# A change to a kernel

A Trainium2 kernel in raw Bass. Each change is traced through the code before it is run; then its result is given, and at the end why.

## The inputs

From the reference program:

~~~python
kernel_name = 'mk_macaron_d2_jaxref_r8_985ae6'
~~~

The reference program's inputs, by name, type and shape:

~~~text
L0_attn_x: float32 [4, 1024, 256]
L0_attn_Wq: float32 [256, 256]
L0_attn_Wk: float32 [256, 256]
L0_attn_Wv: float32 [256, 256]
L0_attn_Wo: float32 [256, 256]
L0_ffn_gate_w: float32 [8, 256]
L0_ffn_w_gate: float32 [8, 128, 256]
L0_ffn_w_up: float32 [8, 128, 256]
L0_ffn_w_down: float32 [8, 256, 128]
L0_ffn_sh_gate: float32 [256, 256]
L0_ffn_sh_up: float32 [256, 256]
L0_ffn_sh_down: float32 [256, 256]
L0_ffn_se_gate_w: float32 [1, 256]
L1_attn_x_proj_w: float32 [96, 256]
L1_attn_dt_proj_w: float32 [256, 64]
L1_attn_dt_proj_b: float32 [256]
L1_attn_A_log: float32 [256, 16]
L1_attn_D: float32 [256]
L1_ffn_down_w: float32 [256, 128]
L1_ffn_down_b: float32 [128]
L1_ffn_up_w: float32 [128, 256]
L1_ffn_up_b: float32 [256]
L1_ffn_router_w: float32 [256, 8]
L1_ffn_router_b: float32 [8]
L1_ffn_shared_w1: float32 [128, 128]
L1_ffn_shared_b1: float32 [128]
L1_ffn_shared_w2: float32 [128, 128]
L1_ffn_shared_b2: float32 [128]
L1_ffn_core_w: float32 [256, 256]
L1_ffn_core_b: float32 [256]
L1_ffn_e0_w1: float32 [128, 128]
L1_ffn_e0_b1: float32 [128]
L1_ffn_e0_w2: float32 [128, 128]
L1_ffn_e0_b2: float32 [128]
L1_ffn_e1_w1: float32 [128, 256]
L1_ffn_e1_b1: float32 [256]
L1_ffn_e1_w2: float32 [256, 128]
L1_ffn_e1_b2: float32 [128]
L1_ffn_e2_w1: float32 [128, 384]
L1_ffn_e2_b1: float32 [384]
L1_ffn_e2_w2: float32 [384, 128]
L1_ffn_e2_b2: float32 [128]
L1_ffn_e3_w1: float32 [128, 512]
L1_ffn_e3_b1: float32 [512]
L1_ffn_e3_w2: float32 [512, 128]
L1_ffn_e3_b2: float32 [128]
L1_ffn_e4_w1: float32 [128, 128]
L1_ffn_e4_b1: float32 [128]
L1_ffn_e4_w2: float32 [128, 128]
L1_ffn_e4_b2: float32 [128]
L1_ffn_e5_w1: float32 [128, 256]
L1_ffn_e5_b1: float32 [256]
L1_ffn_e5_w2: float32 [256, 128]
L1_ffn_e5_b2: float32 [128]
L1_ffn_e6_w1: float32 [128, 384]
L1_ffn_e6_b1: float32 [384]
L1_ffn_e6_w2: float32 [384, 128]
L1_ffn_e6_b2: float32 [128]
L1_ffn_e7_w1: float32 [128, 512]
L1_ffn_e7_b1: float32 [512]
L1_ffn_e7_w2: float32 [512, 128]
L1_ffn_e7_b2: float32 [128]
~~~

## The kernel

This version passes the check below. Parts that the changes do not touch are left out, as marked.

~~~python
from contextlib import ExitStack
import numpy as np
import concourse.bass as bass
from concourse import mybir
ALU = mybir.AluOpType
ACT = mybir.ActivationFunctionType
AX = mybir.AxisListType
F32 = mybir.dt.float32
BF16 = mybir.dt.bfloat16
U32 = mybir.dt.uint32
P = 128
B, T, D = 4, 1024, 256
KD = D // P
TOKENS = B * T
TILES = TOKENS // P
CH = 512
CT = CH // P
CHUNKS = TOKENS // CH
# ... lines 19 to 24 left out
TILE_EXPERT = [e for e in range(E1) for _ in range(HID1[e] // P)]
HT1 = len(TILE_EXPERT)
HEADS, DH = 16, 16
GH = 4
HG = HEADS // GH
# ... lines 30 to 35 stand in the diff
    dve.tensor_tensor(rest, whole, part1, ALU.subtract).then_inc(sem, 1)
    dve.wait_ge(sem, base + 2)
    dve.tensor_copy(part2, rest).then_inc(sem, 1)
    dve.wait_ge(sem, base + 3)
    dve.tensor_tensor(rest2, rest, part2, ALU.subtract).then_inc(sem, 1)
    dve.wait_ge(sem, base + 4)
    return dve.tensor_copy(part3, rest2)
def ffn_moe(nc, tag, x, w, const):
    with ExitStack() as ctx:
        ctx.enter_context(nc.cleanup_on_exit())
        def sb(name, shape, dt=F32):
            return ctx.enter_context(nc.sbuf_tensor(f"{tag}_{name}", shape, dt))
        def psum(name, shape, dt=F32):
            return ctx.enter_context(nc.psum_tensor(f"{tag}_{name}", shape, dt))
        def sem(name):
            return nc.alloc_semaphore(f"{tag}_{name}")
        xn = sb("xn", [P, CT, D])
# ... lines 53 to 77 left out
        misc = psum("misc", [P, CH])
# ... lines 79 to 99 left out
        NORM, CHOOSE, WEIGH = 3, 7, 7
        STEPS = NORM + CHOOSE + WEIGH
# ... lines 102 to 105 left out
        def _(dve):
            def norm_stats(c):
# ... lines 108 to 110 left out
                dve.wait_ge(chain, c * STEPS + 1)
                dve.sem_inc(chain, 1)
# ... lines 113 to 115 left out
                dve.wait_ge(chain, c * STEPS + 3)
# ... lines 117 to 124 left out
            def choose(c):
                base = c * STEPS + NORM
                dve.wait_ge(s_R, c + 1)
                dve.tensor_copy(scores[:, :, :], misc[:, 0:CT * G0].rearrange("p (t g) -> p t g", t=CT)).then_inc(s_Rc, 1)
                dve.wait_ge(s_Rc, c + 1)
                dve.sem_inc(chain, 1)
# ... lines 131 to 134 left out
                dve.sem_inc(chain, 1)
# ... lines 136 to 143 left out
                for k in range(2):
                    dve.tensor_tensor(hit[:, k, :, :], const["iota"][:, :].rearrange("p (a e) -> p a e", a=1).broadcast_to([P, CT, E0]),
                                      at[:, :, k:k + 1].broadcast_to([P, CT, E0]), ALU.is_equal).then_inc(chain, 1)
# ... lines 147 to 193 left out
            dve.sem_inc(s_prod, 2)
            dve.sem_inc(s_hid, 1)
            dve.sem_inc(s_acc, 1)
# ... lines 197 to 212 left out
        def _(act):
            def keep_half(c, par, k):
                act.wait_ge(s_T, c * KD + k + 1)
                act.activation(xnT[:, par, k, :], misc[:, :], ACT.Copy).then_inc(s_Tc, 1)
# ... lines 217 to 219 left out
            def keep_gates(c, par):
                act.wait_ge(s_GT, c + 1)
                act.activation(gT[:, par, :], misc_bf, ACT.Copy).then_inc(s_gT, 1)
# ... lines 223 to 241 left out
            act.sem_inc(s_silu, 2)
# ... lines 243 to 253 left out
        def _(pe):
# ... lines 255 to 315 left out
            pe.sem_inc(s_down, 2)
# ... lines 317 to 326 left out
def ffn_gelu(nc, tag, x, w, const):
    with ExitStack() as ctx:
        ctx.enter_context(nc.cleanup_on_exit())
        def sb(name, shape, dt=F32):
            return ctx.enter_context(nc.sbuf_tensor(f"{tag}_{name}", shape, dt))
        def psum(name, shape, dt=F32):
            return ctx.enter_context(nc.psum_tensor(f"{tag}_{name}", shape, dt))
        def sem(name):
            return nc.alloc_semaphore(f"{tag}_{name}")
# ... lines 336 to 377 left out
        misc = psum("misc", [P, CH])
# ... lines 379 to 410 left out
        NORM, CHOOSE, PICK, WEIGH = 3, 4, 9, 7
        STEPS = NORM + CHOOSE + PICK + WEIGH
# ... lines 413 to 420 left out
        def _(dve):
            def constants():
# ... lines 423 to 431 left out
                dve.tensor_tensor(every[:, :], misc[:, 0:1], b2_all[:, :], ALU.add).then_inc(s_everyd, 1)
            def norm_stats(c):
# ... lines 434 to 436 left out
                dve.wait_ge(chain, c * STEPS + 1)
                dve.sem_inc(chain, 1)
# ... lines 439 to 441 left out
                dve.wait_ge(chain, c * STEPS + 3)
# ... lines 443 to 450 left out
            def choose(c):
# ... lines 452 to 459 left out
                dve.sem_inc(chain, 1)
# ... lines 461 to 465 left out
                dve.sem_inc(chain, 1)
            def pick(c):
# ... lines 468 to 476 left out
                dve.sem_inc(chain, 1)
# ... lines 478 to 523 left out
            def add(c):
                dve.wait_ge(s_end, c + 2)
                for t in range(0, CT, 2):
                    here = x[:, tiles(c, t, 2), :]
# ... lines 528 to 531 left out
                for t in range(0, CT, 2):
                    here = x[:, tiles(c, t, 2), :]
# ... lines 534 to 556 left out
            dve.sem_inc(s_hid, 3)
            dve.sem_inc(s_mixed, 2)
            dve.sem_inc(s_add, 1)
# ... lines 560 to 578 left out
        def _(act):
            def keep_half(c, k):
                act.wait_ge(s_T, c * KD + k + 1)
                act.wait_ge(s_h, c)
                act.activation(xnT[:, k, :], misc[:, :], ACT.Copy).then_inc(s_Tc, 1)
# ... lines 584 to 590 left out
            def h_in(c, par):
                act.wait_ge(s_h, c + 1)
                act.activation(gelu_h[:, par, :], misc[:, :], ACT.Gelu, bias=w["down_b"][:, 0:1]).then_inc(s_gh, 1)
# ... lines 594 to 599 left out
            def keep_gates(c):
                act.wait_ge(s_GT, c + 1)
                act.activation(gT[:, :], misc_bf, ACT.Copy).then_inc(s_gT, 1)
            def keep_spread(c, par, e):
                act.wait_ge(s_G, c * E1 + e + 1)
                act.activation(gate_bc[:, par, e, :], misc[:, :], ACT.Copy).then_inc(s_Gc, 1)
            def unit(c, u):
# ... lines 607 to 609 left out
                act.activation(act_out[:, u % 3, :], u_ps[:, u % 3, :], ACT.Gelu, bias=w["b1"][:, u:u + 1]).then_inc(s_gelu, 1)
# ... lines 611 to 634 left out
            act.sem_inc(s_gelu, 3)
# ... lines 636 to 652 left out
        def _(pe):
# ... lines 654 to 687 left out
            def spread(c, e):
# ... lines 689 to 692 left out
                pe.matmul(misc[:, :], const["pick_gate1"][:, e, :], gT[:, :], start=True, stop=True).then_inc(s_G, 1)
# ... lines 694 to 743 left out
            pe.sem_inc(s_down, 3)
            pe.sem_inc(s_end, 1)
# ... lines 746 to 753 left out
            for u in range(3):
                up(0, 0, u)
            with pe.Fori(0, CHUNKS - 2, 2) as c:
                chunk(c, 0)
# ... lines 758 to 764 stand in the diff
            return ctx.enter_context(nc.sbuf_tensor(f"{tag}_{name}", shape, dt))
        def psum(name, shape, dt=F32):
            return ctx.enter_context(nc.psum_tensor(f"{tag}_{name}", shape, dt))
        def sem(name):
            return nc.alloc_semaphore(f"{tag}_{name}")
        xn = sb("xn", [P, CT, D])
# ... lines 771 to 776 left out
        parts = sb("parts", [P, 2, 3, CH], BF16)
        v_pad = sb("v_pad", [P, CT, HEADS, 2 * DH])
        half = psum("half", [P, 2, CH])
        qk = psum("qk", [P, 4, CH])
        v_ps = psum("v", [P, 2, 2, D])
# ... lines 782 to 795 left out
        s_st = [sem("parts_stored_even"), sem("parts_stored_odd")]
        s_vst = sem("v_stored")
        TQ = 4
        def tiles(c, t, n=1):
            return slice(c * CT + t, c * CT + t + n) if isinstance(c, int) else bass.ds(c * CT + t, n)
        block = ctx.enter_context(nc.Block())
        @block.vector
        def _(dve):
            def chunk(c):
# ... lines 805 to 808 left out
                dve.sem_inc(s_mv, 1)
# ... lines 810 to 820 left out
                for m in range(TQ):
                    b = m % 2
                    dve.wait_ge(s_p1, c * TQ + m + 1)
                    dve.tensor_tensor(rest[:, b, 0, :], qk[:, m, :], parts[:, b, 0, :], ALU.subtract).then_inc(chain, 1)
                    dve.wait_ge(chain, c * TQ * 3 + 3 * m + 1)
                    dve.tensor_copy(parts[:, b, 1, :], rest[:, b, 0, :]).then_inc(chain, 1)
                    dve.wait_ge(chain, c * TQ * 3 + 3 * m + 2)
                    dve.tensor_tensor(rest[:, b, 1, :], rest[:, b, 0, :], parts[:, b, 1, :], ALU.subtract).then_inc(chain, 1)
                    dve.wait_ge(chain, c * TQ * 3 + 3 * m + 3)
                    dve.tensor_copy(parts[:, b, 2, :], rest[:, b, 1, :]).then_inc(s_parts, 1)
# ... lines 831 to 834 left out
        def _(pool):
            pool.memset(v_pad[:, :, :, :], 0.0).then_inc(s_pads, 1)
            pool.wait_ge(s_pads, 1)
            pool.memset(v_pad[:, :, :, DH:DH + 1], 1.0).then_inc(s_pads, 1)
# ... lines 839 to 845 left out
        def _(act):
            act.wait_ge(s_pads, 2)
            def chunk(c):
                for k in range(KD):
                    act.wait_ge(s_T, c * KD + k + 1)
                    act.wait_ge(s_v, 2 * c)
# ... lines 852 to 858 stand in the diff
                    act.wait_ge(s_v, 2 * c + r + 1)
                    act.activation(v_pad[:, 2 * r:2 * r + 2, :, 0:DH],
                                   v_ps[:, r, :, :].rearrange("p a (h d) -> p a h d", d=DH), ACT.Copy).then_inc(s_pad, 1)
            chunk(0)
# ... lines 863 to 865 left out
        def _(pe):
            def chunk(c):
                pe.wait_ge(s_xn, c + 1)
                for k in range(KD):
                    pe.wait_ge(s_Tc, c * KD)
                    for t in range(CT):
                        last = pe.transpose(half[:, k, t * P:(t + 1) * P], xn[:, t, k * P:(k + 1) * P], const["ident"][:, :])
# ... lines 873 to 891 left out
                chunk(c)
        @block.sync
        def _(sp):
            rows = v_rows.rearrange("(n p) f -> p n f", p=P)
# ... lines 896 to 904 stand in the diff
            chunk(0)
# ... lines 906 to 919 stand in the diff
            return ctx.enter_context(nc.sbuf_tensor(f"{tag}_{name}", shape, dt))
        def psum(name, shape, dt=F32):
            return ctx.enter_context(nc.psum_tensor(f"{tag}_{name}", shape, dt))
        def sem(name):
            return nc.alloc_semaphore(f"{tag}_{name}")
        STEPS = B * HG
        HALF = 512
        qs = [sb(f"q_stack{i}", [QK_ROWS + M_ROWS, GH, T], BF16) for i in range(2)]
        ks = [sb(f"k_stack{i}", [QK_ROWS + M_ROWS, GH, T], BF16) for i in range(2)]
        vg = [sb(f"v_group{i}", [P, BT, P]) for i in range(2)]
        probs = sb("probs", [P, 2, GH, T])
        max_of = sb("max_of", [P, 2, GH, BT])
        max_half = sb("max_half", [P, GH * BT])
        row_max = sb("row_max", [P, GH * BT])
        m_rest = sb("m_rest", [P, 2, GH * BT])
# ... lines 935 to 941 stand in the diff
        inv = sb("inv", [P, BT, GH])
        inv_wide = sb("inv_wide", [P, BT, GH, P // GH])
        out_n = sb("out_n", [P, T])
        a_ps = psum("a", [P, 2, HALF])
        b_ps = psum("b", [P, 3, HALF])
        o_ps = psum("o", [P, T])
        misc = psum("misc", [P, HALF])
        misc_bf = misc[0:M_ROWS * GH * BT, 0:P // 2].bitcast(BF16)
        A_TILE = [[(h, lo, min(lo + HALF, P * (i + 1))) for h in range(GH) for lo in range(0, P * (i + 1), HALF)]
                  for i in range(BT)]
        A_UNITS = [(i, *u) for i in range(BT) for u in A_TILE[i]]
        B_UNITS = {j: [(h, lo, (lo // HALF + 1) * HALF) for lo in ([P * j, HALF] if j < BT // 2 else [P * j])
                       for h in range(GH)] for j in range(BT)}
# ... lines 955 to 966 stand in the diff
        s_Ac = sem("a_scores_used")
        chain = sem("dve_steps")
        s_mp = sem("max_parts_ready")
        s_m = [sem("max_rows_even"), sem("max_rows_odd")]
        s_B = sem("b_scores_ready")
        s_exp = sem("b_scores_used")
        s_pv = sem("tile_multiplied")
        s_mo = sem("masked_out_ready")
        s_sum = sem("out_sum_ready")
        s_fill = sem("misc_filled")
        s_used = sem("misc_used")
# ... lines 978 to 980 left out
        def present(it):
            if not isinstance(it, int):
                return list(ORDER)
            return [k for k in ORDER if not (it == 0 and k in BEFORE) and not (it == STEPS - 1 and k == MAXT)
                    and not (it == STEPS and k not in BEFORE)]
        def task(it, k):
            if isinstance(it, int):
                return 1 + sum(len(present(n)) for n in range(it)) + present(it).index(k)
            return it * len(ORDER) - len(BEFORE) + 1 + k
# ... lines 990 to 1006 stand in the diff
        def _(sp):
# ... lines 1008 to 1021 stand in the diff
                    sp.dma_start(qs[par][QK_ROWS + j:QK_ROWS + j + 1, :, :].rearrange("a h t -> a (h t)"),
# ... lines 1023 to 1040 stand in the diff
            with sp.Fori(1, STEPS // 2 - 1) as pair:
                it = pair * 2
                step(it, 0)
                step(it + 1, 1)
            step(STEPS - 2, 0, load_next=False)
        @block.gpsimd
        def _(pool):
            def masked_part(it):
                pool.wait_ge(s_used, task(it, VS1) + 1)
                if not (isinstance(it, int) and it == 0):
                    pool.wait_ge(s_sum, it)
                pool.tensor_tensor(masked_out[:, 0:T - 1], exp_m[:, 0:T - 1], v_masked[:, 0:T - 1], ALU.mult).then_inc(s_mo, 1)
            pool.memset(masked_out[:, T - 1:T], 0.0).then_inc(s_ones, 1)
            masked_part(0)
            masked_part(1)
            with pool.Fori(1, STEPS // 2) as pair:
                it = pair * 2
# ... lines 1058 to 1060 left out
        def _(act):
            def exp_unit(it, j, u):
                h, lo, hi = B_UNITS[j][u]
                n = B_FIRST[j] + u
                if u == 0:
                    act.wait_ge(s_pv, it * BT + j + 1)
                act.wait_ge(s_B, it * NB + n + 1)
                act.activation(probs[:, j % 2, h, lo:hi], b_ps[:, n % 3, lo % HALF:(hi - 1) % HALF + 1],
                               ACT.Exp, scale=float(T) ** -0.5).then_inc(s_exp, 1)
            def keep_max(it):
                act.wait_ge(s_fill, before_max(it) + 1)
                if not (isinstance(it, int) and it == 0):
                    act.wait_ge(s_B, (it - 1) * NB + 1)
                act.activation(m_rows[:, :], misc_bf, ACT.Copy).then_inc(s_used, 1)
            def task_of_act(it, k):
                if k in present(it):
                    if k in (EXPM0, EXPM1):
                        c = (k == EXPM1) * HALF
                        act.wait_ge(s_fill, task(it, k) + 1)
                        if k == EXPM0 and not (isinstance(it, int) and it == 0):
                            act.wait_ge(s_mo, it)
# ... lines 1082 to 1092 stand in the diff
                            act.wait_ge(s_on, 2 * (it - 1))
                        act.activation(inv_wide[:, :, :, :].rearrange("p i h d -> p (i h) d"),
                                       inv[:, :, :].rearrange("p i (h a) -> p (i h) a", a=1).broadcast_to([P, BT * GH, P // GH]),
                                       ACT.Copy).then_inc(s_invw, 1)
                    if k == MAXT:
                        keep_max(it + 1)
            def step(it):
                for j in range(BT):
                    for what, u in plan(j):
                        if what == "b":
                            exp_unit(it, j, u)
                        if what == "t":
                            task_of_act(it, u)
            act.sem_inc(s_exp, 3)
            keep_max(0)
            step(0)
            step(1)
            with act.Fori(1, STEPS // 2 - 1) as pair:
                it = pair * 2
                step(it)
                step(it + 1)
            step(STEPS - 2)
            step(STEPS - 1)
            for k in BEFORE:
                task_of_act(STEPS, k)
        @block.vector
        def _(dve):
            def maximum(it, n):
                i, h, lo, hi = A_UNITS[n]
                dve.wait_ge(s_A, it * NA + n + 1)
                dve.tensor_reduce(max_of[:, lo // HALF, h, i:i + 1], a_ps[:, n % 2, 0:hi - lo], AX.X, ALU.max).then_inc(s_Ac, 1)
            M_STEPS = 6
            def finish_maxima(it):
                base = it * M_STEPS
                flat = lambda a: a.rearrange("p h i -> p (h i)")
                dve.wait_ge(s_Ac, it * NA + NA + 2)
# ... lines 1129 to 1134 left out
            def sum_up(it):
                dve.wait_ge(s_pv, it * BT + BT + 2)
                dve.wait_ge(s_mo, it + 1)
                if not (isinstance(it, int) and it == 0):
                    dve.wait_ge(s_on, 2 * it)
                for half in range(2):
                    c = slice(half * HALF, (half + 1) * HALF)
                    last = dve.tensor_tensor(out_sum[:, c], masked_out[:, c], o_ps[:, c], ALU.add)
                last.then_inc(s_sum, 1)
            def task_of_dve(it, k):
                if k in present(it):
                    if k == DEN:
                        dve.wait_ge(s_fill, task(it, k) + 1)
                        dve.reciprocal(inv[:, :, :].rearrange("p i h -> p (i h)"), misc[:, 0:BT * GH]).then_inc(s_inv, 1)
                        dve.wait_ge(s_inv, it)
                        dve.sem_inc(s_used, 1)
                    if k in (INV0, INV1):
                        half = (k == INV1) * 1
                        dve.wait_ge(s_fill, task(it, k) + 1)
                        c = slice(half * HALF, (half + 1) * HALF)
                        dve.tensor_tensor(out_n[:, c], out_sum[:, c], misc[:, :], ALU.mult).then_inc(s_on, 1)
                        dve.wait_ge(s_on, 2 * (it - 1) + half + 1)
                        dve.sem_inc(s_used, 1)
                    if k in (PROJ0, PROJ1, PROJ2, PROJ3):
                        dve.wait_ge(s_fill, task(it, k) + 1)
                        p = [PROJ0, PROJ1, PROJ2, PROJ3].index(k)
# ... lines 1161 to 1175 stand in the diff
                        if what == "t":
                            task_of_dve(it, u)
            dve.memset(max_of[:, :, :, :], -3e38).then_inc(s_ones, 1)
            for i in range(2):
                dve.memset(ks[i][QK_ROWS:QK_ROWS + M_ROWS, :, :], -1.0).then_inc(s_ones, 1)
            dve.sem_inc(s_Ac, 2)
            dve.wait_ge(s_ones, 4)
# ... lines 1183 to 1196 stand in the diff
        @block.tensor
        def _(pe):
# ... lines 1199 to 1205 stand in the diff
                                 ks[par][0:QK_ROWS, h, lo:hi], start=True, stop=True)
                if diagonal:
                    last = pe.matmul(a_ps[:, n % 2, hi - P - lo:hi - lo], const["ident_bf"][:, :], const["hide_right"][:, :],
                                     start=False, stop=True, skip_group_check=True)
                last.then_inc(s_A, 1)
            def score_b(it, par, j, u):
# ... lines 1212 to 1217 stand in the diff
                pe.wait_ge(s_exp, it * NB + n + 1)
                last = pe.matmul(b_ps[:, n % 3, at:at + hi - lo], ks[par][:, h, j * P:(j + 1) * P], qs[par][:, h, lo:hi],
                                 start=True, stop=True)
                if diagonal:
                    last = pe.matmul(b_ps[:, n % 3, at:at + P], const["ident_bf"][:, :], const["hide_below"][:, :],
                                     start=False, stop=True, skip_group_check=True)
                last.then_inc(s_B, 1)
            def values(it, par, j, half, end):
                if j == 0 and half == 0 and not (isinstance(it, int) and it == 0):
                    pe.wait_ge(s_sum, it)
                pe.wait_ge(s_exp, it * NB + B_FIRST[j + 1] + 3)
                for h, lo, hi in B_UNITS[j]:
                    if lo // HALF == half:
                        last = pe.matmul(o_ps[32 * h:32 * h + 32, lo:hi], vg[par][:, j, 32 * h:32 * h + 32],
                                         probs[:, j % 2, h, lo:hi], start=(j == 0),
                                         stop=(j == (BT // 2 - 1 if half == 0 else BT - 1)), skip_group_check=True)
                if end:
                    last.then_inc(s_pv, 1)
            def turn_max(it):
                pe.wait_ge(s_mp, it + 1)
                if not (isinstance(it, int) and it == 0):
                    pe.wait_ge(s_used, before_max(it))
                pe.transpose(misc_bf, m_parts[:, :, :].rearrange("p j n -> p (j n)"), const["ident_bf"][:, :]).then_inc(s_fill, 1)
            def task_of_pe(it, par, k):
                if k == MAXT:
                    if k in present(it):
                        turn_max(it + 1)
                elif k in present(it):
                    pe.wait_ge(s_used, task(it, k))
                    if k == DEN:
                        pe.wait_ge(s_sum, it)
                        for i in range(BT):
                            mm = pe.matmul(misc[:, i * GH:(i + 1) * GH], out_sum[:, i * P:(i + 1) * P], const["pick_den"][:, :],
                                           start=True, stop=True)
                    if k in (INV0, INV1):
                        pe.wait_ge(s_invw, it)
                        for i in range(BT // 2):
                            mm = pe.matmul(misc[:, i * P:(i + 1) * P],
                                           inv_wide[:, (k == INV1) * (BT // 2) + i, :, :].rearrange("p h d -> p (h d)"),
                                           const["ident"][:, :], start=True, stop=True)
                    if k in (PROJ0, PROJ1, PROJ2, PROJ3):
                        pe.wait_ge(s_on, 2 * it)
                        p = [PROJ0, PROJ1, PROJ2, PROJ3].index(k)
                        g = (it - 1) % HG
                        for a in range(2):
                            i = 2 * p + a
                            mm = pe.matmul(misc[:, a * D:(a + 1) * D], out_n[:, i * P:(i + 1) * P],
                                           w["wo"][:, bass.ds(g, 1), :].rearrange("p a d -> p (a d)"), start=True, stop=True)
                    if k in (EXPM0, EXPM1):
                        c = (k == EXPM1) * HALF
                        pe.sem_inc(s_em, 1)
# ... lines 1269 to 1289 stand in the diff
                        if what == "t":
                            task_of_pe(it, par, u)
                values(it, par, BT - 1, 1, end=True)
            pe.sem_inc(s_pv, 2)
            pe.wait_ge(s_ones, 4)
# ... lines 1295 to 1300 stand in the diff
                pe.get_value_cache().nocache = True
# ... lines 1302 to 1309 stand in the diff
    with ExitStack() as ctx:
        ctx.enter_context(nc.cleanup_on_exit())
        def sb(name, shape, dt=F32):
            return ctx.enter_context(nc.sbuf_tensor(f"{tag}_{name}", shape, dt))
        def psum(name, shape, dt=F32):
            return ctx.enter_context(nc.psum_tensor(f"{tag}_{name}", shape, dt))
        def sem(name):
            return nc.alloc_semaphore(f"{tag}_{name}")
# ... lines 1318 to 1321 left out
        xn = sb("xn", [P, CT, D])
# ... lines 1323 to 1347 left out
        misc = [psum(f"misc{i}", [P, CH]) for i in range(3)]
# ... lines 1349 to 1354 left out
        s_fill = sem("misc_filled")
# ... lines 1356 to 1381 left out
        def filled(c, k, last=False):
# ... lines 1383 to 1387 left out
        def used_dve(c, k, last=False):
# ... lines 1389 to 1397 left out
        def _(dve):
            def norm_stats(c):
# ... lines 1400 to 1403 left out
                dve.sem_inc(s_mv, 1)
# ... lines 1405 to 1415 left out
            def split_bc(beside):
                c = chunk_of(beside)
                dve.wait_ge(s_fill, filled(beside, BC))
# ... lines 1419 to 1430 left out
                dve.sem_inc(s_bcp, 1)
            def biased(beside, m):
                c = chunk_of(beside)
                dve.wait_ge(s_fill, filled(beside, DT0 + m))
# ... lines 1435 to 1450 left out
            def slot(c, par, s, last=False):
# ... lines 1452 to 1459 left out
                if par == 0:
                    first = 0.0
                else:
                    dve.wait_ge(s_state, (c - 1) * STATES + s + 1)
                    first = state[:, s:s + 1]
# ... lines 1465 to 1469 left out
                    last = dve.scalar_tensor_tensor(out=y_out[:, m, :], in0=xnT[:, par, m, :], scalar=w["D"][:, m:m + 1],
                                                    in1=y_ps[:, m, :], op0=ALU.mult, op1=ALU.add)
                last.then_inc(s_yout, 1)
            def add(c, last):
                for r in range(2):
                    dve.wait_ge(s_fill, filled(c, OUT0 + r, last))
                    here = x[:, tiles(c, 2 * r, 2), :]
                    b = bank(c, OUT0 + r if not last else r)
                    dve.tensor_tensor(here, b[:, :].rearrange("p (a d) -> p a d", a=2), here, ALU.add).then_inc(s_dve, 1)
# ... lines 1479 to 1497 left out
            dve.sem_inc(s_drive, 2)
            dve.sem_inc(s_h, 4)
            dve.sem_inc(s_yout, 1)
# ... lines 1501 to 1519 left out
        def _(pool):
# ... lines 1521 to 1536 left out
            pool.sem_inc(s_hc, 4)
# ... lines 1538 to 1545 left out
        def _(act):
            def keep(beside, k, out):
                act.wait_ge(s_fill, filled(beside, k))
# ... lines 1549 to 1555 left out
                act.activation(out, src, ACT.Copy).then_inc(s_act, 1)
            def logs(c, m):
# ... lines 1558 to 1560 left out
                act.activation(z_log[:, m, :], z_exp[:, m, :], ACT.Ln, bias=const["one"][:, 0:1]).then_inc(s_log, 1)
            def slot(c, par, s):
                n, m = c * SLOTS + s, s % 2
                if m == 0:
# ... lines 1565 to 1567 left out
                    act.activation(c_bc[:, (s // 2) % 2, :], c_ps[:, :], ACT.Copy).then_inc(s_ck, 1)
# ... lines 1569 to 1587 left out
            act.sem_inc(s_ck, 1)
# ... lines 1589 to 1602 left out
        def _(pe):
            def turn_halves(beside):
# ... lines 1605 to 1608 left out
                for k in range(KD):
                    for t in range(CT):
                        last = pe.transpose(bank(beside, TA + k)[:, t * P:(t + 1) * P], xn[:, t, k * P:(k + 1) * P], const["ident"][:, :])
                    last.then_inc(s_fill, 1)
            def project(beside, par):
# ... lines 1614 to 1616 left out
                last.then_inc(s_fill, 1)
# ... lines 1618 to 1621 left out
                last.then_inc(s_fill, 1)
            def steps(beside):
                pe.wait_ge(s_act, used_act(beside, LOW))
                for m in range(KD):
                    pe.matmul(bank(beside, DT0 + m)[:, :], w["dt_w"][:, m * P:(m + 1) * P], low[:, :], start=True, stop=True).then_inc(s_fill, 1)
            def turn_bc(beside):
# ... lines 1628 to 1631 left out
                last.then_inc(s_fill, 1)
# ... lines 1633 to 1646 left out
            def turn_out(c, last):
                pe.wait_ge(s_yout, c + 2)
                for r in range(2):
                    pe.wait_ge(s_dve, 3 + 5 * c + (3 if not last else 0))
                    b = bank(c, OUT0 + r if not last else r)
                    for a in range(2):
                        for m in range(KD):
                            t = 2 * r + a
                            mm = pe.transpose(b[:, a * D + m * P:a * D + (m + 1) * P], y_out[:, m, t * P:(t + 1) * P], const["ident"][:, :])
                    mm.then_inc(s_fill, 1)
# ... lines 1657 to 1675 left out
            pe.sem_inc(s_y, 4)
# ... lines 1677 to 1688 left out
def build(nc, ins, out, stages):
    with ExitStack() as ctx:
        def keep(names):
            return {n: ctx.enter_context(nc.sbuf_tensor("w_" + n, list(ins[n].shape), ins[n].dtype)) for n in names}
        def load(sp, kept, here):
            for n, t in kept.items():
                sp.dma_start(t[tuple(slice(None) for _ in t.shape)], ins[n]).then_inc(here, 16)
        def weights(kept, prefix):
            return {n[len(prefix):]: t for n, t in kept.items() if n.startswith(prefix)}
# ... lines 1698 to 1704 stand in the diff
        s_late = ctx.enter_context(nc.semaphore("late_inputs_here"))
        s_out = ctx.enter_context(nc.semaphore("outputs_there"))
        with nc.Block() as block:
            @block.sync
            def _(sp):
                x_tiles = ins["x"].rearrange("b (t p) d -> p (b t) d", p=P)
                for c in range(CHUNKS):
                    sp.dma_start(x[:, c * CT:(c + 1) * CT, :], x_tiles[:, c * CT:(c + 1) * CT, :]).then_inc(s_x, 16)
                load(sp, early, s_early)
                sp.wait_ge(s_x, 16 * CHUNKS)
                sp.wait_ge(s_early, 16 * len(early))
        const = dict(early)
        for n, s in enumerate(stages):
# ... lines 1718 to 1725 stand in the diff
                with nc.Block() as block:
                    @block.sync
                    def _(sp):
                        load(sp, second, s_late)
                        sp.wait_ge(s_late, 16 * len(second))
            if s == "scan_mixer":
                scan_mixer(nc, f"a{n}", x, weights(const, "sc_"), const)
            if s == "ffn_gelu":
                ffn_gelu(nc, f"a{n}", x, weights(const, "f1_"), const)
        with nc.Block() as block:
            @block.sync
            def _(sp):
                o_tiles = out.rearrange("b (t p) d -> p (b t) d", p=P)
                for c in range(CHUNKS):
                    sp.dma_start(o_tiles[:, c * CT:(c + 1) * CT, :], x[:, c * CT:(c + 1) * CT, :]).then_inc(s_out, 16)
                sp.wait_ge(s_out, 16 * CHUNKS)
STAGES = ["ffn_moe", "attention", "ffn_moe", "load_second_layer", "ffn_gelu", "scan_mixer", "ffn_gelu"]
def lay_out(inputs):
    a = {k: np.asarray(v) for k, v in inputs.items()}
    bf = mybir.dt.np(BF16)
    rows = lambda m: np.ascontiguousarray(m.reshape(m.shape[0] // P, P, *m.shape[1:]).swapaxes(0, 1))
    g = {"x": a["L0_attn_x"]}
    g["f0_router"] = rows(np.concatenate([a["L0_ffn_gate_w"], a["L0_ffn_se_gate_w"]], 0).T)
    for mine, routed, shared in (("f0_gate", "L0_ffn_w_gate", "L0_ffn_sh_gate"), ("f0_up", "L0_ffn_w_up", "L0_ffn_sh_up")):
        units = np.concatenate([a[routed], a[shared].reshape(2, P, D)], 0)
        g[mine] = np.ascontiguousarray(units.reshape(UNITS0, P, KD, P).transpose(3, 0, 2, 1))
    down = np.concatenate([a["L0_ffn_w_down"].transpose(0, 2, 1), a["L0_ffn_sh_down"].T.reshape(2, P, D)], 0)
    g["f0_down"] = np.ascontiguousarray(down.transpose(1, 0, 2))
    for n in "qkv":
        g["at_w" + n] = rows(a["L0_attn_W" + n])
    wo = np.zeros((HG, GH, 2 * DH, D), np.float32)
    wo[:, :, 0:DH] = a["L0_attn_Wo"].reshape(HG, GH, DH, D)
    g["at_wo"] = np.ascontiguousarray(wo.reshape(HG, P, D).transpose(1, 0, 2))
    cols = lambda v: np.ascontiguousarray(v.reshape(KD, P, *v.shape[1:]).swapaxes(0, 1))
    g["sc_A_log"], g["sc_dt_b"], g["sc_D"] = cols(a["L1_attn_A_log"]), cols(a["L1_attn_dt_proj_b"]), cols(a["L1_attn_D"])
    g["sc_low"] = rows(a["L1_attn_x_proj_w"][0:RANK].T)
    g["sc_bc"] = rows(a["L1_attn_x_proj_w"][RANK:].T)
    g["sc_dt_w"] = np.ascontiguousarray(a["L1_attn_dt_proj_w"].T)
    one = lambda v: np.ascontiguousarray(np.broadcast_to(v[None], (P, v.shape[0])))
    g["f1_router"] = rows(a["L1_ffn_router_w"])
    g["f1_router_b"] = one(a["L1_ffn_router_b"])
    g["f1_down_w"] = rows(a["L1_ffn_down_w"])
    g["f1_down_b"] = a["L1_ffn_down_b"].reshape(P, 1)
    w1 = [a[f"L1_ffn_e{e}_w1"] for e in range(E1)] + [a["L1_ffn_shared_w1"]]
    g["f1_w1"] = np.ascontiguousarray(np.concatenate(w1, 1).reshape(P, HT1 + 1, P))
    b1 = [a[f"L1_ffn_e{e}_b1"] for e in range(E1)] + [a["L1_ffn_shared_b1"]]
    g["f1_b1"] = np.ascontiguousarray(np.concatenate(b1).reshape(HT1 + 1, P).T)
    w2 = [a[f"L1_ffn_e{e}_w2"] for e in range(E1)] + [a["L1_ffn_shared_w2"]]
    g["f1_w2"] = rows(np.concatenate(w2, 0))
    b2 = [a[f"L1_ffn_e{e}_b2"] for e in range(E1)] + [a["L1_ffn_shared_b2"]]
    g["f1_b2"] = np.ascontiguousarray(np.stack(b2, 1))
    g["f1_up_w"], g["f1_core_w"] = a["L1_ffn_up_w"], rows(a["L1_ffn_core_w"])
    g["f1_up_b"], g["f1_core_b"] = one(a["L1_ffn_up_b"]), one(a["L1_ffn_core_b"])
    g["ident"] = np.eye(P, dtype=np.float32)
    g["ident_bf"] = np.eye(P, dtype=bf)
    g["iota"] = np.tile(np.arange(E0, dtype=np.float32), (P, 1))
    g["minus_half"] = np.full((P, 8), -0.5, np.float32)
    g["pick_gate"] = np.ascontiguousarray(
        np.broadcast_to(np.tile(np.eye(G0), (3, 1))[:, :, None], (3 * G0, G0, P)).astype(bf))
# ... lines 1785 to 1796 stand in the diff
    g["one"] = np.ones((P, 1), np.float32)
    g["pick_bc"] = np.ascontiguousarray(
        np.broadcast_to(np.tile(np.eye(2 * STATES), (3, 1))[:, :, None], (6 * STATES, 2 * STATES, P)).astype(bf))
    g["pick_gate1"] = np.ascontiguousarray(
        np.broadcast_to(np.tile(np.eye(E1), (3, 1))[:, :, None], (3 * E1, E1, P)).astype(bf))
    g["cost"] = np.tile(np.float32(1e-7) * np.array([2 * P * h for h in HID1], np.float32), (P, 1))
    return g
def kernel(**inputs):
# ... lines 1805 to 1808 left out
    for name, v in lay_out(inputs).items():
        arrays[f"in_{name}"] = v
        ins[name] = nc.dram_tensor(f"in_{name}", v.shape, mybir.dt.from_np(v.dtype), kind="ExternalInput").ap()
    out = nc.dram_tensor("out_0", (B, T, D), F32, kind="ExternalOutput").ap()
    build(nc, ins, out, STAGES)
    return _run(nc, [arrays], core_ids=[0]).results[0]["out_0"]
~~~

## The check

Each version is built for the chip and then run in the instruction-level simulator with its race detector on. The run must end, and the outputs must be finite and agree with the reference within bounds. A version can fail by a data race, a semaphore race, a deadlock, NaN or inf, wrong values, a read of memory that it has not written, or a refusal by the build. The simulator fills memory that was never written with NaN and refuses most reads of bytes that still belong to an earlier tile.

## Change 1, to the kernel above

~~~diff
--- before.py
+++ after.py
@@ -30,6 +30,11 @@
 BT = T // P
 STATES = 16
 RANK = 64
+Q_PART = [0, 0, 1, 1, 0, 2]
+K_PART = [0, 1, 0, 1, 2, 0]
+QK_ROWS = len(Q_PART) * DH
+M_ROWS = 3
+HIDDEN = -1e30
 def three_parts(dve, sem, base, whole, part1, rest, part2, rest2, part3):
     dve.tensor_copy(part1, whole).then_inc(sem, 1)
     dve.wait_ge(sem, base + 1)
@@ -758,7 +763,7 @@
                 chunk(c + 1, 1)
             chunk(CHUNKS - 2, 0)
             chunk(CHUNKS - 1, 1, last=True)
-def attention_inputs(nc, tag, x, w, const, qk_parts, v_rows):
+def attention_inputs(nc, tag, x, w, const, qk_stacks, v_rows):
     with ExitStack() as ctx:
         ctx.enter_context(nc.cleanup_on_exit())
         def sb(name, shape, dt=F32):
@@ -852,7 +857,7 @@
                     act.activation(xnT[:, k, :], half[:, k, :], ACT.Copy).then_inc(s_Tc, 1)
                 for m in range(TQ):
                     act.wait_ge(s_qk, c * TQ + m + 1)
-                    act.wait_ge(s_st[m % 2], 48 * (2 * c + m // 2))
+                    act.wait_ge(s_st[m % 2], 16 * len(Q_PART) * (2 * c + m // 2))
                     act.activation(parts[:, m % 2, 0, :], qk[:, m, :], ACT.Copy).then_inc(s_p1, 1)
                 act.wait_ge(s_vst, 16 * c)
                 for r in range(2):
@@ -896,9 +901,10 @@
             def chunk(c):
                 for m in range(TQ):
                     sp.wait_ge(s_parts, c * TQ + m + 1)
-                    for j in range(3):
-                        sp.dma_start(qk_parts[m // 2, j, (m % 2) * P:(m % 2 + 1) * P, slice(c * CH, (c + 1) * CH) if isinstance(c, int) else bass.ds(c * CH, CH)],
-                                     parts[:, m % 2, j, :]).then_inc(s_st[m % 2], 16)
+                    heads = slice((m % 2) * P // DH, (m % 2 + 1) * P // DH)
+                    for n, part in enumerate(K_PART if m // 2 else Q_PART):
+                        sp.dma_start(qk_stacks[m // 2, heads, n * DH:(n + 1) * DH, slice(c * CH, (c + 1) * CH) if isinstance(c, int) else bass.ds(c * CH, CH)],
+                                     parts[:, m % 2, part, :]).then_inc(s_st[m % 2], 16)
                 sp.wait_ge(s_pad, 2 * c + 2)
                 sp.dma_start(rows[:, tiles(c, 0, CT), :],
                              v_pad[:, :, :, :].rearrange("p t h d -> p t (h d)")).then_inc(s_vst, 16)
@@ -906,14 +912,9 @@
             with sp.Fori(1, CHUNKS) as c:
                 chunk(c)
             for s in s_st:
-                sp.wait_ge(s, 48 * 2 * CHUNKS)
+                sp.wait_ge(s, 16 * len(Q_PART) * 2 * CHUNKS)
             sp.wait_ge(s_vst, 16 * CHUNKS)
-Q_PART = [0, 0, 1, 1, 0, 2]
-K_PART = [0, 1, 0, 1, 2, 0]
-QK_ROWS = len(Q_PART) * DH
-M_ROWS = 3
-HIDDEN = -1e30
-def attention(nc, tag, x, w, const, qk_parts, v_rows):
+def attention(nc, tag, x, w, const, qk_stacks, v_rows):
     with ExitStack() as ctx:
         ctx.enter_context(nc.cleanup_on_exit())
         def sb(name, shape, dt=F32):
@@ -935,7 +936,6 @@
         m_parts = sb("m_parts", [P, M_ROWS, GH * BT], BF16)
         m_rows = sb("m_rows", [M_ROWS * GH * BT, P], BF16)
         exp_m = sb("exp_m", [P, T])
-        v_later = sb("v_later", [P, BT])
         v_masked = sb("v_masked", [P, T])
         masked_out = sb("masked_out", [P, T])
         out_sum = sb("out_sum", [P, T])
@@ -955,12 +955,16 @@
         NA = len(A_UNITS)
         B_FIRST = [sum(len(B_UNITS[j]) for j in range(n)) for n in range(BT + 1)]
         NB = B_FIRST[BT]
-        A_UNTIL = [0, 12, 22, 30, 38, 43, NA, NA, NA]
-        EXPM0, EXPM1, DEN, LATER, INV0, VS0, INV1, VS1, PROJ0, PROJ1, PROJ2, MAXT, PROJ3 = ORDER = range(13)
+        EARLY = A_UNITS.index((BT // 2, 0, 0, HALF))
+        NEXT = [EARLY, 23, 30, 37, 43, NA, NA, NA, NA]
+        AFTER = [0, 0, 0, 0, 0, 0, 2, 9, EARLY]
+        EXPM0, EXPM1, DEN, VS1, VS0, INV0, INV1, PROJ0, PROJ1, PROJ2, MAXT, PROJ3 = ORDER = range(12)
         BEFORE = (DEN, INV0, INV1, PROJ0, PROJ1, PROJ2, PROJ3)
-        TASKS = [[[EXPM0], [EXPM1]], [[DEN], [LATER]], [[INV0], [VS0]], [[INV1], [VS1]],
-                 [[PROJ0]], [[PROJ1]], [[PROJ2]], [[MAXT, PROJ3]]]
+        TASKS = [[[EXPM0], [EXPM1]], [[DEN], [VS1]], [[VS0], [INV0]], [[INV1], [PROJ0]],
+                 [[PROJ1]], [[PROJ2]], [[MAXT]], [[PROJ3]]]
         s_ld = [sem(f"half{half}_loaded_{par}") for par in ("even", "odd") for half in range(2)]
+        s_ldv = [sem("v_loaded_even"), sem("v_loaded_odd")]
+        s_vm = sem("v_masked_tile_ready")
         s_ones = sem("constants_set")
         s_em = sem("exp_max_begun")
         s_A = sem("a_scores_ready")
@@ -990,17 +994,19 @@
         def before_max(it):
             return 0 if isinstance(it, int) and it == 0 else task(it - 1, MAXT)
         def plan(j):
-            nb, a, n = len(B_UNITS[j]), A_UNTIL[j], A_UNTIL[j + 1] - A_UNTIL[j]
-            halves = [] if j == 0 else sorted({lo // HALF for _, lo, _ in B_UNITS[j - 1]})
+            nb, halves = len(B_UNITS[j]), [] if j == 0 else sorted({lo // HALF for _, lo, _ in B_UNITS[j - 1]})
             order = []
             for u in range(nb):
                 order.append(("b", u))
-                order += [("a", a + k) for k in range(n * u // nb, n * (u + 1) // nb)]
+                for name, until in (("a", NEXT), ("early a", AFTER)):
+                    n = until[j + 1] - until[j]
+                    order += [(name, until[j] + k) for k in range(n * u // nb, n * (u + 1) // nb)]
+                if u % GH == 1:
+                    order += [("t", k) for k in TASKS[j][u // GH]]
                 if u % GH == GH - 1:
                     here = halves if u == nb - 1 else halves[:1]
                     halves = halves[len(here):]
                     order += [("v", (half, half == 1)) for half in here]
-                    order += [("t", k) for k in TASKS[j][u // GH]]
             return order
         block = ctx.enter_context(nc.Block())
         @block.sync
@@ -1008,14 +1014,13 @@
             rows = v_rows.rearrange("(n p) f -> p n f", p=P)
             def load(it, par, half):
                 b, g = it // HG, it % HG
-                c, here = slice(half * HALF, (half + 1) * HALF), s_ld[2 * par + half]
-                for stack, which, order in ((qs, 0, Q_PART), (ks, 1, K_PART)):
-                    for s, part in enumerate(order):
-                        sp.dma_start(stack[par][s * DH:(s + 1) * DH, :, c],
-                                     qk_parts[which, part, bass.ds(g * GH * DH, GH * DH), bass.ds(b * T + half * HALF, HALF)]
-                                     .rearrange("(h d) t -> d h t", d=DH)).then_inc(here, 16)
-                sp.dma_start(vg[par][:, half * (BT // 2):(half + 1) * (BT // 2), :],
-                             rows[:, bass.ds(b * BT + half * (BT // 2), BT // 2), bass.ds(g * P, P)]).then_inc(here, 16)
+                for which, stack in ((0, qs), (1, ks)):
+                    sp.dma_start(stack[par][0:QK_ROWS, :, half * HALF:(half + 1) * HALF],
+                                 qk_stacks[which, bass.ds(g * GH, GH), :, bass.ds(b * T + half * HALF, HALF)]
+                                 .rearrange("h r t -> r h t")).then_inc(s_ld[2 * par + half], 16)
+            def load_v(it, par):
+                b, g = it // HG, it % HG
+                sp.dma_start(vg[par][:, :, :], rows[:, bass.ds(b * BT, BT), bass.ds(g * P, P)]).then_inc(s_ldv[par], 16)
             def max_rows(it, par):
                 sp.wait_ge(s_used, before_max(it) + 1)
                 for j in range(M_ROWS):
@@ -1023,18 +1028,19 @@
                                  m_rows[j * GH * BT:(j + 1) * GH * BT, :]).then_inc(s_m[par], 16)
             def step(it, par, last=False, load_next=True):
                 if load_next:
-                    sp.wait_ge(s_pv, it * BT + BT // 2 + 2)
-                    sp.wait_ge(s_used, task(it, VS1) + 1)
-                    sp.wait_ge(s_B, it * NB + B_FIRST[BT // 2 + 1])
+                    sp.wait_ge(s_used, task(it, EXPM1) + 1)
+                    sp.wait_ge(s_B, it * NB + B_FIRST[BT // 2])
                     load(it + 2, par, 0)
                 if not last:
                     max_rows(it + 1, 1 - par)
                 if load_next:
                     sp.wait_ge(s_pv, it * BT + BT + 2)
                     load(it + 2, par, 1)
+                    load_v(it + 2, par)
             for it in range(2):
                 for half in range(2):
                     load(it, it, half)
+                load_v(it, it)
             max_rows(0, 0)
             step(0, 0)
             step(1, 1)
@@ -1082,11 +1088,17 @@
                         act.activation(exp_m[:, c:c + HALF], misc[:, :], ACT.Exp, scale=float(T) ** -0.5).then_inc(s_used, 1)
                     if k in (VS0, VS1):
                         act.wait_ge(s_fill, task(it, k) + 1)
-                        for n in range(BT // 2):
-                            i = (k == VS1) * (BT // 2) + n
-                            last = act.activation(v_masked[:, i * P:(i + 1) * P], misc[:, n * P:(n + 1) * P], ACT.Identity,
-                                                  bias=v_later[:, i:i + 1])
-                        last.then_inc(s_used, 1)
+                        for i in reversed(range(BT // 2, BT) if k == VS1 else range(BT // 2)):
+                            here = misc[:, (i % (BT // 2)) * P + (i == 0):(i % (BT // 2) + 1) * P]
+                            out = v_masked[:, max(i * P - 1, 0):(i + 1) * P - 1]
+                            if i == BT - 1:
+                                last = act.activation(out, here, ACT.Copy)
+                            else:
+                                act.wait_ge(s_vm, it * BT + BT - 1 - i)
+                                last = act.activation(out, here, ACT.Identity, bias=v_masked[:, (i + 1) * P - 1:(i + 1) * P])
+                            last.then_inc(s_vm, 1)
+                        act.wait_ge(s_vm, it * BT + (BT // 2 if k == VS1 else BT))
+                        act.sem_inc(s_used, 1)
                     if k == DEN:
                         act.wait_ge(s_inv, it)
                         if not (isinstance(it, int) and it == 1):
@@ -1161,15 +1173,14 @@
                         b = (it - 1) // HG
                         where = x[:, bass.ds(b * BT + 2 * p, 2), :]
                         dve.tensor_tensor(where, misc[:, :].rearrange("p (a d) -> p a d", a=2), where, ALU.add).then_inc(s_used, 1)
-                    if k == LATER:
-                        dve.wait_ge(s_fill, task(it, k) + 1)
-                        dve.tensor_copy(v_later[:, :], misc[:, 0:BT]).then_inc(s_used, 1)
-            def step(it, first=False, last=False):
+            def step(it, first=False, ahead=2):
                 if not first:
                     sum_up(it - 1)
                 for j in range(BT):
                     for what, u in plan(j):
-                        if what == "a" and not last:
+                        if what == "early a" and ahead >= 2:
+                            maximum(it + 2, u)
+                        if what == "a" and ahead >= 1:
                             maximum(it + 1, u)
                             if u == NA - 1:
                                 finish_maxima(it + 1)
@@ -1183,14 +1194,16 @@
             for n in range(NA):
                 maximum(0, n)
             finish_maxima(0)
+            for n in range(EARLY):
+                maximum(1, n)
             step(0, first=True)
             step(1)
             with dve.Fori(1, STEPS // 2 - 1) as pair:
                 it = pair * 2
                 step(it)
                 step(it + 1)
-            step(STEPS - 2)
-            step(STEPS - 1, last=True)
+            step(STEPS - 2, ahead=1)
+            step(STEPS - 1, ahead=0)
             sum_up(STEPS - 1)
             for k in BEFORE:
                 task_of_dve(STEPS, k)
@@ -1199,7 +1212,7 @@
             def score_a(it, par, n):
                 i, h, lo, hi = A_UNITS[n]
                 if (i, h, lo) in ((0, 0, 0), (BT // 2, 0, 0)):
-                    pe.wait_ge(s_ld[2 * par + (i > 0)], 13 * 16 * (it // 2 + 1))
+                    pe.wait_ge(s_ld[2 * par + (i > 0)], 2 * 16 * (it // 2 + 1))
                 diagonal = hi == P * (i + 1)
                 pe.wait_ge(s_Ac, it * NA + n + 1)
                 last = pe.matmul(a_ps[:, n % 2, 0:hi - lo], qs[par][0:QK_ROWS, h, i * P:(i + 1) * P],
@@ -1212,6 +1225,7 @@
                 h, lo, hi = B_UNITS[j][u]
                 n = B_FIRST[j] + u
                 if n == 0:
+                    pe.wait_ge(s_ldv[par], 16 * (it // 2 + 1))
                     pe.wait_ge(s_m[par], 16 * M_ROWS * (it // 2 + 1))
                 diagonal = lo == P * j
                 at = lo % HALF
@@ -1269,21 +1283,19 @@
                         for h in range(GH):
                             mm = pe.matmul(misc[32 * h:32 * h + 32, :], ks[par][QK_ROWS:QK_ROWS + M_ROWS, h, 0:32],
                                            qs[par][QK_ROWS:QK_ROWS + M_ROWS, h, c:c + HALF], start=True, stop=True)
-                    if k == LATER:
-                        for t in range(1, BT):
-                            mm = pe.matmul(misc[:, 0:BT], vg[par][:, t, :], const["later"][:, t, :],
-                                           start=(t == 1), stop=(t == BT - 1))
                     if k in (VS0, VS1):
                         for n in range(BT // 2):
                             mm = pe.matmul(misc[:, n * P:(n + 1) * P], vg[par][:, (k == VS1) * (BT // 2) + n, :],
-                                           const["after"][:, :], start=True, stop=True)
+                                           const["onward"][:, :], start=True, stop=True)
                     mm.then_inc(s_fill, 1)
-            def step(it, par, last=False):
+            def step(it, par, ahead=2):
                 for j in range(BT):
                     for what, u in plan(j):
                         if what == "b":
                             score_b(it, par, j, u)
-                        if what == "a" and not last:
+                        if what == "early a" and ahead >= 2:
+                            score_a(it + 2, par, u)
+                        if what == "a" and ahead >= 1:
                             score_a(it + 1, 1 - par, u)
                         if what == "v":
                             values(it, par, j - 1, *u)
@@ -1295,6 +1307,8 @@
             for n in range(NA):
                 score_a(0, 0, n)
             turn_max(0)
+            for n in range(EARLY):
+                score_a(1, 1, n)
             step(0, 0)
             step(1, 1)
             with pe.Fori(1, STEPS // 2 - 1) as pair:
@@ -1302,8 +1316,8 @@
                 it = pair * 2
                 step(it, 0)
                 step(it + 1, 1)
-            step(STEPS - 2, 0)
-            step(STEPS - 1, 1, last=True)
+            step(STEPS - 2, 0, ahead=1)
+            step(STEPS - 1, 1, ahead=0)
             for k in BEFORE:
                 task_of_pe(STEPS, 0, k)
 def scan_mixer(nc, tag, x, w, const):
@@ -1698,7 +1712,7 @@
         x = ctx.enter_context(nc.sbuf_tensor("x", [P, TILES, D], F32))
         late = [n for n in ins if n.startswith(("f1_", "sc_")) or n in ("pick_gate1", "pick_bc", "cost")]
         early = keep([n for n in ins if n != "x" and n not in late])
-        qk_parts = nc.dram_tensor("qk_parts", (2, 3, D, TOKENS), BF16, kind="Internal").ap()
+        qk_stacks = nc.dram_tensor("qk_stacks", (2, HEADS, QK_ROWS, TOKENS), BF16, kind="Internal").ap()
         v_rows = nc.dram_tensor("v_rows", (TOKENS, HEADS * 2 * DH), F32, kind="Internal").ap()
         s_x = ctx.enter_context(nc.semaphore("x_here"))
         s_early = ctx.enter_context(nc.semaphore("early_inputs_here"))
@@ -1718,8 +1732,8 @@
             if s == "ffn_moe":
                 ffn_moe(nc, f"a{n}", x, weights(early, "f0_"), const)
             if s == "attention":
-                attention_inputs(nc, f"a{n}i", x, weights(early, "at_"), const, qk_parts, v_rows)
-                attention(nc, f"a{n}", x, weights(early, "at_"), const, qk_parts, v_rows)
+                attention_inputs(nc, f"a{n}i", x, weights(early, "at_"), const, qk_stacks, v_rows)
+                attention(nc, f"a{n}", x, weights(early, "at_"), const, qk_stacks, v_rows)
             if s == "load_second_layer":
                 second = keep(late)
                 const.update(second)
@@ -1785,12 +1799,10 @@
     query, key = np.arange(P)[:, None], np.arange(P)[None]
     g["hide_right"] = np.where(key > query, np.float32(HIDDEN), np.float32(0)).astype(bf)
     g["hide_below"] = np.ascontiguousarray(g["hide_right"].T)
-    g["after"] = np.ascontiguousarray((key > query).astype(np.float32).T)
+    g["onward"] = np.ascontiguousarray((key >= query).astype(np.float32).T)
     floor = np.zeros((P, GH, BT), np.float32)
     floor[P - 1, :, BT - 1] = -3e38
     g["floor"] = floor.reshape(P, GH * BT)
-    g["later"] = np.ascontiguousarray(np.broadcast_to(
-        (np.arange(BT)[:, None] > np.arange(BT)[None]).astype(np.float32)[None], (P, BT, BT)))
     pick = np.zeros((P, GH), np.float32)
     pick[np.arange(GH) * 2 * DH + DH, np.arange(GH)] = 1
     g["pick_den"] = pick
~~~

### Trace

1. Hunks in order.
   - Constants `Q_PART` to `HIDDEN` move up.
   - `attention_inputs` takes `qk_stacks`. The `s_st` wait becomes `16 * len(Q_PART) * (...)`, and sp stores six copies per tile to DRAM.
   - `attention` drops `v_later` and adds `EARLY`, `NEXT`, `AFTER`, a new `ORDER` and `TASKS`, `s_ldv` and `s_vm`.
   - `plan` emits "early a" units and moves tasks to `u % GH == 1`.
   - sp `load` becomes two DMAs per half, with `load_v` separate and new waits in `step`.
   - ACT's VS0/VS1 branch writes `v_masked` one column earlier, chained through `s_vm`.
   - DVE drops LATER. DVE and PE `step` get `ahead`, and the prologues run units 0 to EARLY-1 of step 1.
   - PE waits `2 * 16` on `s_ld` and adds `s_ldv`; VS uses `const["onward"]`.
   - `build` and `lay_out` replace the tensors and remove `later`.

2. Stores. `parts[:, m % 2, part, :]` is [128, 512], and the destination is 8 heads x 16 rows x 512. Could the unequal shapes be refused? The unchanged `max_rows` DMA already pairs a one-partition [1, 4096] destination with a [32, 128] source, so unequal shapes alone are not refused. Each m adds 6*16 = 96 to `s_st[m % 2]`. For chunk c, m=2, the ACT wait is 96*(2c+1), which is every earlier store of that parity. The final wait is 96*8 with CHUNKS=8, written as `16*6*2*8` = 1536, and sixteen stores of 96 make 1536. The counts agree.

3. Layout. Row n*16+d of head h holds part `Q_PART[n]` of that head's feature d. `load` reads `bass.ds(g * GH, GH)` heads, rearranges to r h t and fills rows 0 to 95. That matches the old stack order. Two DMAs of 16 per half give 32 per use, and PE waits `2 * 16 * (it // 2 + 1)`. Closed.

4. Unit counts. Tiles i<4 have 4 A units and i>=4 have 8, so NA=48 and EARLY=16. `NEXT` is 16, 23, 30, 37, 43, 48 and then flat; `AFTER` is 0 through j=5, then 2, 9, 16. A step does units 16..47 of it+1 in j=0..4, then 0..15 of it+2 in j=5..7. The prologue does all of step 0 and 0..15 of step 1. The global order is unbroken, so `s_A`, `s_Ac` and bank `n % 2` keep alternating (48 is even). `ahead=1` drops the early units of a missing step 16, and `ahead=0` drops both.

5. Does an early load overwrite live operands? Half 0 for it+2 waits `s_B` at `it * NB + B_FIRST[4]`, that is it*48+32. B units from j=4 on use `ks` columns and `lo` from 512 up. Every A unit of step `it` was issued on PE before those B units, and the Trainium skill's TensorE page has matmuls complete in program order. Half 1 and V wait `s_pv` at it*8+10, which is all eight value tiles. VS matmuls precede the last of those on PE. Early units read only columns 0..511, behind `s_ld`. Closed for both stacks and V.

6. `max_of` is rewritten by early maxima only after `finish_maxima(it + 1)` at j=4 of the DVE plan. That function's inner lines are left out, so their chain waits cannot be quoted.

7. Could the new schedule hang? Early A at j=5 needs the half-0 load, which needs only B units through j=3 and EXPM1 at j=0, u=5. sp reaches that load before waiting in `max_rows` for MAXT at j=6. PE's unit 16 in the next step needs half 1, issued after the last `s_pv` of this one. `TASKS` flattened gives exactly `ORDER`, so `task` numbers follow the issue order on all engines. No cycle appears.

8. ACT's suffix chain. For VS1 i runs 7, 6, 5, 4: i=7 copies to columns 895..1022, and i=6 waits it*8+1 before reading column 895 as bias. VS0 runs 3..0; i=3 waits it*8+4 and reads column 511, written by i=4 at 511..638. i=0 takes 127 columns to 0..126. Each `s_vm` wait is met by the producer's completion, and the closing waits are it*8+4 and it*8+8 before `sem_inc(s_used, 1)`. Inclusive sums shifted by one equal the old exclusive sums. Arithmetic and same-engine read-after-write both close.

9. Who consumes `v_masked`? Only Pool: `pool.wait_ge(s_used, task(it, VS1) + 1)`, then `pool.tensor_tensor(masked_out[:, 0:T - 1], exp_m[:, 0:T - 1], v_masked[:, 0:T - 1], ALU.mult)`. No hunk touches these lines. The old order had VS0 before VS1, so the wait covered both. The new order is `DEN, VS1, VS0, INV0`. Is the low half still covered?
   - At it=0, `present(0)` is EXPM0, EXPM1, VS1, VS0, MAXT, so `task(0, VS1)` = 3 and Pool waits for 4.
   - `s_used` is 1 after `keep_max(0)`, 2 and 3 after EXPM0 and EXPM1, and 4 after VS1. VS0 makes it 5.
   - PE's VS0 fill itself waits `s_used` at `task(0, VS0)` = 4, so every VS0 write of columns 0..510 follows the value that releases Pool.

10. Does another wait hold Pool or ACT? At it=0 Pool has no `s_sum` wait. For later steps `pool.wait_ge(s_sum, it)` concerns the previous output sum, made at the start of DVE's step, long before VS0. ACT's VS0 waits are `s_fill` and `s_vm`; neither comes from Pool. The `s_mo` wait in EXPM0 protects the next step only. So Pool's read of the low half and ACT's VS0 writes of it have no order in either direction, in every step.

11. What surfaces? In step 0 Pool is released before VS0 has even been filled, so it reads bytes VS0 has not produced. Whether those hold NaN or leftovers of earlier stages depends on addresses, so an unwritten read or NaN is possible. Wrong values would follow in any case. The unordered SBUF pair is independent of what the bytes hold.

12. Forecast. The one fault found is certain on every schedule: Pool's wait names VS1, which is no longer the later half, and the race detector should meet the clash on `v_masked[:, 0:511]` between Pool and ACT. A read of unwritten memory or NaN ranks second, wrong values third. A data race is the expected first failure.

Verdict before the run: it fails with a data race (chance of passing: 4 in 100).

### Result

The version read memory that it had not written, or went out of bounds.

~~~text
RuntimeError: Attempt to read data for sbuf tensor a1_v_masked (id: 71) accessed memory that's partially uninitialized
~~~

## Trying a fix

Step 9 found this fault: the unwritten `a1_v_masked` bytes are the low columns 0..510 that `VS0` has yet to fill when `VS1` releases Pool. The wait has to name the later task; keeping the order `VS1`, `VS0` preserves ACT's suffix chain.

~~~diff
--- before.py
+++ after.py
@@ -1053,5 +1053,5 @@
         def _(pool):
             def masked_part(it):
-                pool.wait_ge(s_used, task(it, VS1) + 1)
+                pool.wait_ge(s_used, task(it, VS0) + 1)
                 if not (isinstance(it, int) and it == 0):
                     pool.wait_ge(s_sum, it)
~~~

ACT raises `s_used` for VS0 only after `s_vm` reaches `it * BT + BT`, so all 1023 columns are written before Pool reads. The next overwrite follows EXPM0's `s_mo` wait. At it=0 the count becomes 5, which needs nothing from Pool, so no cycle arises. The remaining risk is a second fault in the early schedule, for instance around the left-out lines of `finish_maxima`. Chance of passing: 88 in 100.

The patched version passed the check.

The run confirms that waiting for VS0 removes the unwritten read and that no second fault stops the check; the patched version was not run on a chip. The try's phrase "needs nothing from Pool" is too wide: PE first waits for `s_ones` to reach 4, and one of those increments comes from Pool's `memset` of `masked_out`. That `memset` stands before `masked_part(0)` on Pool, so there is still no cycle. The patch cures the fault without surplus order, because the one Pool instruction reads both halves. It gives up a start between VS1 and VS0, which was the fault itself. No hunk of the early schedule was tested alone, so none is proven separately.

## Why change 1 failed

The deciding rule is that a semaphore wait covers only work that is ordered before the increments it counts. In the earlier kernel VS0 came before VS1, so the same wait covered both halves. The Trainium skill's architecture page says that engines run in parallel and synchronize only through semaphores. A chip (not run) could therefore also multiply stale or unset bytes.

The trace in hindsight. Steps 9 and 10 found the right wait and the right columns. Step 9's "Only Pool" is too narrow, since ACT also reads single columns of `v_masked` as `bias`, as step 8 says; those reads are ordered by `s_vm`.

The miss is in steps 11 and 12. Step 12 ranked the data race above the unwritten read. Step 11 said that the content "depends on addresses", with NaN or leftovers of earlier stages. For Pool's read here the stated check closes both branches: never-written memory is NaN, and this read of bytes of an earlier tile would be refused. Step 11's "Wrong values would follow in any case" is false too: the run stopped at the refused read, before any output could be compared. Step 9's own numbers already showed that in step 0 Pool is free to read before the low half's first write.

Step 2 also gives the final wait as "96*8". The line `16 * len(Q_PART) * 2 * CHUNKS` is 96*16 = 1536, as the same sentence then says.

To carry over. When a change reorders numbered tasks on a shared semaphore, recheck every waiter that names one task as the last of a group. If the released reader runs ahead of a buffer's first write, this check may report an unwritten read before it reports a race.
